# A change to a kernel

A Trainium2 kernel in raw Bass. Each change is traced through the code before it is run; then its result is given, and at the end why.

## The inputs

From the reference program:

~~~python
kernel_name = 'mk_gnn_resnorm_d4_gnn_r64_be6ec7'
~~~

The reference program's inputs, by name, type and shape:

~~~text
x: float32 [50000, 128]
src: int32 [12500]
dst: int32 [12500]
edge_attr_128: float32 [12500, 128]
edge_type_8: int32 [12500]
L0_gnn_W1: float32 [384, 128]
L0_gnn_b1: float32 [128]
L0_gnn_W2: float32 [128, 128]
L0_gnn_b2: float32 [128]
L0_gnn_U1: float32 [256, 128]
L0_gnn_ub1: float32 [128]
L0_gnn_U2: float32 [128, 128]
L0_gnn_ub2: float32 [128]
L0_gnn_gamma: float32 [128]
L0_gnn_beta: float32 [128]
L1_gnn_W: float32 [128, 256]
L1_gnn_b: float32 [128]
L2_gnn_W_rel: float32 [8, 128, 128]
L2_gnn_W_self_w: float32 [128, 128]
L2_gnn_W_self_b: float32 [128]
L3_gnn_W1: float32 [256, 128]
L3_gnn_b1: float32 [128]
L3_gnn_W2: float32 [128, 1]
L3_gnn_b2: float32 [1]
L3_gnn_Wl: float32 [128, 128]
L3_gnn_bl: float32 [128]
~~~

## The kernel

This version passes the check below. Parts that the changes do not touch are left out, as marked.

~~~python
import concourse.bass as bass
from concourse import mybir
from contextlib import ExitStack
F32, BF16, I32, U32 = mybir.dt.float32, mybir.dt.bfloat16, mybir.dt.int32, mybir.dt.uint32
ALU = mybir.AluOpType
ACT = mybir.ActivationFunctionType
N, E, D, R = 50000, 12500, 128, 8
P, T = 125, 4
B = P * T
G = E // B
AW = 132
SINK = B
EPS = 1e-5
TABLES = "natural_log_exp_and_others"
Q = N // G // B
# ... lines 16 to 24 left out
class Banks:
    def __init__(self, m, products, read):
        self.m, self.K, self.read = m, products, read
        self.of = [k % 3 for k in range(products)]
# ... lines 29 to 32 left out
    def free(self, eng, g, k):
        before = max(n for n in range(k - self.K, k) if self.of[n % self.K] == self.of[k])
        if not (isinstance(g, int) and self.K * g + before < 0):
            eng.wait_ge(self.read, self.K * g + before + 1)
def index(ap):
    return bass.IndirectOffsetOnAxis(ap=ap, axis=0)
# ... lines 39 to 42 left out
def allocate(nc, m, ctx, prefix):
    m.spent, m.fresh = m.spent + m.fresh, []
    def sb(name, shape, dt=F32):
        return ctx.enter_context(nc.sbuf_tensor(f"{prefix}_{name}", shape, dt))
# ... lines 47 to 49 left out
    def pool_sem(name):
        return m.ctx.enter_context(nc.semaphore(f"{prefix}_{name}"))
# ... lines 52 to 70 left out
        sb, sem, pool_sem = allocate(nc, m, ctx, "setup")
# ... lines 72 to 147 left out
            pe.wait_ge(raw_in, 48)
            pe.wait_ge(made, 10)
            for i in range(3):
                nc.tensor.transpose(m.pm[0][:, i * D:(i + 1) * D], raw[:, i, :], m.ident[:, :]).then_inc(turned, 1)
class Dedupe:
    def __init__(self, nc, m, sb, sem, lead, width):
# ... lines 154 to 160 stand in the diff
        self.split_part, self.split_done = sem("split_part"), sem("split_done")
        if lead:
            self.early = sb("early", [P, T, P], BF16)
            self.off = sb("off", [P, T])
            self.lidx = [sb(f"lidx{i}", [P, T], U32) for i in range(2)]
            self.early_done, self.cnt_mm = sem("early_done"), sem("cnt_mm")
            self.off_done, self.lidx_done = sem("off_done"), sem("lidx_done")
    def dve_same(self, dve, g, par, ids):
        nc, m = self.nc, self.m
        if self.lead:
            dve.wait_ge(self.lidx_done, g)
# ... lines 172 to 196 stand in the diff
        nc, m = self.nc, self.m
        dve.wait_ge(self.lidx_done, g)
        nc.vector.tensor_tensor(self.off[:, :], m.sink[:, :], self.key[:, :], ALU.subtract).then_inc(self.off_done, 1)
        dve.wait_ge(self.cnt_mm, g + 1)
        dve.wait_ge(self.off_done, 3 * g + 1)
        nc.vector.scalar_tensor_tensor(self.off[:, :], m.pz[0:P, 0:T], 0.5, self.off[:, :], ALU.is_gt,
                                       ALU.mult).then_inc(self.off_done, 1)
        dve.wait_ge(self.off_done, 3 * g + 2)
        nc.vector.tensor_tensor(self.off[:, :], self.off[:, :], self.key[:, :], ALU.add).then_inc(self.off_done, 1)
        dve.wait_ge(self.off_done, 3 * g + 3)
        dve.wait_ge(stored, nth(16, g, par) - 16)
        if not (isinstance(g, int) and g < 2):
# ... lines 209 to 211 left out
    def upper(x):
        return x.bitcast(BF16).rearrange("p t (n h) -> p t n h", h=2)[:, :, :, 1]
    def pool_split(self, pool, g, msg):
        nc = self.nc
        pool.wait_ge(self.sum_mm, g)
        nc.gpsimd.tensor_tensor(self.rest[0][:, :, :], msg, self.upper(msg), ALU.subtract).then_inc(self.split_part, 1)
# ... lines 218 to 224 stand in the diff
        pe.wait_ge(self.sum_copied, 2 * g)
        parts = [self.upper(x) for x in (msg, self.rest[0][:, :, :], self.rest[1][:, :, :])]
        for i in range(T):
# ... lines 228 to 234 stand in the diff
        act.wait_ge(self.sum_mm, g + 1)
        for i in range(2):
            self.nc.scalar.copy(dst[:, 2 * i:2 * i + 2, 0:self.width],
                                self.m.pa[i][0:P, 0:2 * AW].rearrange("p (c n) -> p c n", c=2)[:, :, 0:self.width]
                                ).then_inc(self.sum_copied, 1)
def act_softplus(nc, act, exp_done, n, z, buf, bias):
# ... lines 241 to 247 left out
def edges_mlp(nc, m, a):
    with ExitStack() as ctx:
        sb, sem, pool_sem = allocate(nc, m, ctx, "p0")
# ... lines 251 to 254 left out
        xT = [sb(f"xT{i}", [128, B]) for i in range(7)]
        hid = sb("hid", [128, B])
        dhid = [[sb(f"dhid{i}{q}", [128, B]) for q in range(Q)] for i in range(2)]
        msg = sb("msg", [P, T, AW])
# ... lines 259 to 268 left out
        t_done, t_copied = sem("t_done"), sem("t_copied")
        mm_done, mm_read = sem("mm_done"), sem("mm_read")
        exp_done, ln_done, low_done, prepared = sem("exp_done"), sem("ln_done"), sem("low_done"), sem("prepared")
        sp_began, pool_began = sem("sp_began"), sem("pool_began")
        dd = Dedupe(nc, m, sb, sem, lead=True, width=AW)
        J, K = 7, 10
# ... lines 275 to 283 left out
        def _(sp):
# ... lines 285 to 287 left out
            def load(g, par):
                until(src_in[par], nth(64, g, par) - 64)
                until(dst_in[par], nth(64, g, par) - 64)
                if not (isinstance(g, int) and g < 2):
                    until(dd.same_done, g - 1)
                    until(t_done, J * (g - 1))
# ... lines 294 to 297 left out
                sp.dma_start(dd.krow[par][:, :], a["src"][bass.ds(B * g, B)].partition_broadcast(P)
# ... lines 299 to 303 left out
            def store(g, par, more=True):
# ... lines 305 to 316 left out
                until(dd.lidx_done, g + 1)
                sp.dma_start(m.lead[0][bass.ds(g, 1), :, :].rearrange("g p n -> (g p) n"),
                             dd.lidx[par][:, :].bitcast(I32)).then_inc(lead_stored[par], 16)
# ... lines 320 to 338 left out
        def _(pool):
            clear_spent(pool, m)
            def gather(g, par):
                pool.wait_ge(ids_in[par], nth(48, g, par))
                pool.wait_ge(x_stored[par], nth(16, g, par) - 16)
                if not (isinstance(g, int) and g < 2):
                    pool.wait_ge(t_done, J * (g - 1))
                settled(pool, pool_began)
                for s, got in ((0, src_in), (1, dst_in)):
                    for j in range(T):
                        k = T * s + j
                        pool.indirect_dma_start(out=gx[par][:, k, :], out_offset=None, in_=a["x"][:, :],
                                                in_offset=index(ids[par][:, k:k + 1].bitcast(U32))
                                                ).then_inc(got[par], 16)
            def scatter(g, par):
                pool.wait_ge(dd.lidx_done, g + 1)
                pool.wait_ge(dd.sum_copied, 2 * (g + 1))
                pool.wait_ge(summed, 64 * g)
                settled(pool, pool_began)
                for j in range(T):
                    pool.indirect_dma_start(out=m.table[0][:, :], out_offset=index(dd.lidx[par][:, j:j + 1]),
                                            in_=out[par][:, j, :], in_offset=None, compute_op=ALU.add
                                            ).then_inc(summed, 16)
            def split(g):
                pool.wait_ge(mm_read, K * g + 4 + 1)
                dd.pool_split(pool, g, msg[:, :, :])
            def turn(g, par, more=True):
                split(g)
                if more:
                    gather(g + 2, par)
                scatter(g, par)
# ... lines 370 to 372 left out
            turn(0, 0)
            with pool.Fori(1, G - 2, 2) as g:
                turn(g, 1)
                turn(g + 1, 0)
            turn(G - 2, 1, False)
            turn(G - 1, 0, False)
            pool.wait_ge(summed, 64 * G)
        @block.tensor
        def _(pe):
            def turn(g, par, k, tiles):
                pe.wait_ge(t_copied, J * g + k + 1)
                bank = m.pt[(par * J + k) % 2]
                for j in range(T):
                    last = nc.tensor.transpose(bank[:, j * P:(j + 1) * P], tiles(j), m.ident[0:P, 0:P])
                last.then_inc(t_done, 1)
            def node_hidden(g, k):
                q = NODE[k]
                pe.wait_ge(t_copied, J * g + 3 + q + 3)
                banks.free(pe, g, k)
                nc.tensor.matmul(banks.bank(k)[:, 0:B], m.u1[:, 0, :], xT[3 + q][:, :], start=True,
                                 stop=True).then_inc(mm_done, 1)
            def node_output(g, par, q):
# ... lines 395 to 397 left out
                nc.tensor.matmul(banks.bank(6 + q)[:, 0:B], m.u2[:, :], dhid[par][q][:, :], start=True,
                                 stop=True).then_inc(mm_done, 1)
            def first_turns(g, par):
                pe.wait_ge(src_in[par], nth(64, g, par))
                turn(g, par, 0, lambda j: gx[par][:, j, :])
                pe.wait_ge(dst_in[par], nth(64, g, par))
                turn(g, par, 1, lambda j: gx[par][:, T + j, :])
                pe.wait_ge(ea_in[par], nth(16, g, par))
                turn(g, par, 2, lambda j: ea[par][:, j, :])
                pe.wait_ge(dx_in[par], nth(32, g, par))
                turn(g, par, 3, lambda j: dx[par][:, j, :])
            def step(g, par):
                pe.wait_ge(t_copied, J * g + 2 + 3)
                banks.free(pe, g, 0)
                for c in range(3):
                    last = nc.tensor.matmul(banks.bank(0)[:, 0:B], m.w1[:, c, :], xT[c][:, :], start=(c == 0),
                                            stop=(c == 2))
                last.then_inc(mm_done, 1)
                turn(g, par, 4, lambda j: dx[par][:, T + j, :])
                node_hidden(g, 1)
                turn(g, par, 5, lambda j: dx[par][:, 2 * T + j, :])
# ... lines 419 to 425 stand in the diff
                nc.tensor.matmul(banks.bank(4)[0:P, :], m.ones3[:, 0:P], m.b2row[:, :], start=True, stop=False)
                for j in range(T):
                    last = nc.tensor.matmul(banks.bank(4)[0:P, j * D:(j + 1) * D], hid[:, j * P:(j + 1) * P], m.w2[:, :],
                                            start=False, stop=(j == T - 1))
                last.then_inc(mm_done, 1)
                node_hidden(g, 5)
                if not (isinstance(g, int) and g == G - 1):
# ... lines 433 to 444 stand in the diff
            act.sem_inc(t_copied, 2)
            def copy(g, par, k):
                act.wait_ge(t_done, J * g + k + 1)
                if not (isinstance(g, int) and g == 0):
                    used = 0 if k < 3 else [n for n in NODE if NODE[n] == k - 3][0]
                    act.wait_ge(mm_done, K * (g - 1) + used + 1)
                nc.scalar.copy(xT[k][:, :], m.pt[(par * J + k) % 2][:, 0:B]).then_inc(t_copied, 1)
            def softplus(g, k, buf, bias):
                act.wait_ge(mm_done, K * g + k + 1)
                act_softplus(nc, act, exp_done, 5 * g + HID[k] + 1, banks.bank(k)[:, 0:B], buf, bias
                             ).then_inc(ln_done, 1)
            def sums(g, par):
                if not (isinstance(g, int) and g < 2):
                    act.wait_ge(summed, 64 * (g - 1))
                dd.act_sum(act, g, out[par])
            def step(g, par):
                if not (isinstance(g, int) and g == 0):
                    act.wait_ge(mm_done, K * (g - 1) + 4 + 1)
                softplus(g, 0, hid[:, :], m.b_b1)
                act.wait_ge(h_stored[par], nth(64, g, par) - 64)
                copy(g, par, 4)
                softplus(g, 1, dhid[par][0][:, :], m.b_ub1)
                copy(g, par, 5)
                softplus(g, 2, dhid[par][1][:, :], m.b_ub1)
                copy(g, par, 6)
                if not (isinstance(g, int) and g == 0):
# ... lines 471 to 473 left out
                if not (isinstance(g, int) and g == G - 1):
                    for k in range(4):
                        copy(g + 1, 1 - par, k)
            for k in range(4):
                copy(0, 0, k)
# ... lines 479 to 481 left out
        def _(dve):
            nc.vector.memset(msg[:, :, D:AW], 0.0).then_inc(prepared, 1)
            dve.wait_ge(prepared, 1)
            nc.vector.memset(msg[:, :, D:D + 1], 1.0).then_inc(prepared, 1)
            def finish(g, k, buf, bias):
                dve.wait_ge(ln_done, 5 * g + HID[k] + 1)
                dve_softplus(nc, dve, low_done, 5 * g + HID[k] + 1, banks.bank(k)[:, 0:B], buf, bias
                             ).then_inc(mm_read, 1)
            def step(g, par):
# ... lines 491 to 494 left out
                dve.wait_ge(mm_done, K * g + 5)
                dve.wait_ge(dd.sum_mm, g)
                nc.vector.tensor_copy(msg[:, :, 0:D], banks.bank(4)[0:P, :].rearrange("p (t n) -> p t n", t=T)
                                      ).then_inc(mm_read, 1)
                dve.wait_ge(ids_in[par], nth(48, g, par))
                dd.dve_same(dve, g, par, ids[par][:, 0:T])
                finish(g, 5, dhid[par][3][:, :], m.b_ub1)
                for q in range(Q):
                    if q == 3:
                        dd.dve_lead(dve, g, par, lead_stored[par], summed)
                    dve.wait_ge(mm_done, K * g + 7 + q)
                    nc.vector.bn_stats(m.stats[:, bass.ds(Q * g + q, 1), :].rearrange("p a b -> p (a b)"),
                                       banks.bank(6 + q)[:, 0:B]).then_inc(mm_read, 1)
            each_step(dve, step)
def nodes_mlp(nc, m, a):
    with ExitStack() as ctx:
        sb, sem, pool_sem = allocate(nc, m, ctx, "p1")
# ... lines 512 to 515 left out
        xT = [sb(f"xT{i}", [128, B]) for i in range(4)]
        h1 = [[sb(f"h1{i}{e}", [128, B]) for e in range(2)] for i in range(2)]
        h0 = sb("h0", [128, B])
# ... lines 519 to 526 left out
        t_done, t_copied = sem("t_done"), sem("t_copied")
        mm_done, mm_read = sem("mm_done"), sem("mm_read")
# ... lines 529 to 532 left out
        J, K = 4, 5
# ... lines 534 to 538 left out
        def _(sp):
# ... lines 540 to 542 left out
            def load(g, par):
                if not (isinstance(g, int) and g < 2):
                    until(ga_in[par], nth(128, g, par) - 128)
                    until(t_done, J * (g - 1))
# ... lines 547 to 578 left out
        def _(pool):
            clear_spent(pool, m)
            def step(g, par):
                pool.wait_ge(ids_in[par], nth(32, g, par))
                if not (isinstance(g, int) and g < 2):
                    pool.wait_ge(t_done, J * (g - 1))
                    pool.wait_ge(deg_done, g - 1)
                settled(pool, pool_began)
                for k in range(2 * T):
                    pool.indirect_dma_start(out=ga[par][:, k, :], out_offset=None, in_=m.table[0][:, :],
                                            in_offset=index(ids[par][:, k:k + 1].bitcast(U32))).then_inc(ga_in[par], 16)
# ... lines 590 to 605 left out
        def _(pe):
            def turn(g, k, tiles):
                pe.wait_ge(t_copied, J * g + k + 1)
                for j in range(T):
                    last = nc.tensor.transpose(m.pt[k % 2][:, j * P:(j + 1) * P], tiles(j), m.ident[0:P, 0:P])
                last.then_inc(t_done, 1)
            def hidden(g, k, x, sums=None):
                banks.free(pe, g, k)
                last = nc.tensor.matmul(banks.bank(k)[:, 0:B], m.u1[:, 0, :], xT[x][:, :], start=True, stop=sums is None)
                if sums is not None:
                    last = nc.tensor.matmul(banks.bank(k)[:, 0:B], m.u1[:, 1, :], xT[sums][:, :], start=False, stop=True)
                last.then_inc(mm_done, 1)
            def output(g, k, hid):
# ... lines 619 to 623 left out
                last.then_inc(mm_done, 1)
# ... lines 625 to 633 left out
            def step(g, par):
                pe.wait_ge(xs_in[par], nth(16, g, par))
                turn(g, 0, lambda j: xs[par][:, j, :])
                pe.wait_ge(ga_in[par], nth(128, g, par))
                turn(g, 1, lambda j: ga[par][:, j, 0:D])
                pe.wait_ge(t_copied, J * g + 0 + 3)
                hidden(g, 0, 0)
                turn(g, 2, lambda j: xs[par][:, T + j, :])
                pe.wait_ge(t_copied, J * g + 1 + 3)
                hidden(g, 1, 0, 1)
                turn(g, 3, lambda j: ga[par][:, T + j, 0:D])
                pe.wait_ge(t_copied, J * g + 3 + 3)
                hidden(g, 2, 2, 3)
                if not (isinstance(g, int) and g == 0):
# ... lines 648 to 653 left out
        def _(act):
            nc.scalar.preload_act_table_set(TABLES)
            act.sem_inc(t_copied, 2)
            def copy(g, k):
                act.wait_ge(t_done, J * g + k + 1)
                act.wait_ge(mm_done, K * g)
                nc.scalar.copy(xT[k][:, :], m.pt[k % 2][:, 0:B]).then_inc(t_copied, 1)
            def softplus(g, k, buf):
                act.wait_ge(mm_done, K * g + k + 1)
                act_softplus(nc, act, exp_done, 3 * g + k + 1, banks.bank(k)[:, 0:B], buf, m.b_ub1).then_inc(ln_done, 1)
            def step(g, par):
                copy(g, 0)
                copy(g, 1)
                softplus(g, 0, h0[:, :])
                act.wait_ge(h_stored[par], nth(32, g, par) - 32)
                copy(g, 2)
                softplus(g, 1, h1[par][0][:, :])
                copy(g, 3)
# ... lines 672 to 674 left out
        def _(dve):
            def finish(g, k, buf):
                dve.wait_ge(ln_done, 3 * g + k + 1)
                dve_softplus(nc, dve, low_done, 3 * g + k + 1, banks.bank(k)[:, 0:B], buf, m.b_ub1).then_inc(mm_read, 1)
# ... lines 679 to 682 left out
            def step(g, par):
# ... lines 684 to 688 left out
                if not (isinstance(g, int) and g == 0):
# ... lines 690 to 695 left out
                dve.wait_ge(mm_done, K * g + 4)
                nc.vector.tensor_copy(base[:, :, :], u0).then_inc(mm_read, 1)
                dve.wait_ge(mm_done, K * g + 5)
# ... lines 699 to 705 left out
        sb, sem, pool_sem = allocate(nc, m, ctx, "bn")
# ... lines 707 to 763 left out
def layers(nc, m, a, phase, out):
    plan = dense_plan(phase)
    S = len(plan)
    with ExitStack() as ctx:
        sb, sem, pool_sem = allocate(nc, m, ctx, f"l{phase}")
        ends = [("end", e) for e in range(2)]
        nodes = [("node", s, l) for s in range(S) for l in (3, 2, 1, 0)]
        if S == 2:
            units = [ends[0]] + nodes[0:4] + [ends[1]] + nodes[4:8]
        elif S == 1:
            units = ends + nodes
        else:
            units = ends
        U = len(units)
        def turns_of(u):
# ... lines 779 to 802 stand in the diff
                    if late:
                        order += late.pop(0)
        if late:
            order += late.pop(0)
# ... lines 807 to 815 stand in the diff
        ids = [sb(f"ids{i}", [P, 2 * T], I32) for i in range(2)]
        xs = [sb(f"xs{i}", [P, 2 * T, D]) for i in range(2)]
        xo = [sb(f"xo{i}", [P, 2 * T, D]) for i in range(2)]
        if phase > 1:
            ga = [sb(f"ga{i}", [P, 2 * T, AW]) for i in range(2)]
            factor = sb("factor", [P, 2, 2 * T])
        if phase in (2, 4):
            deg = [sb(f"deg{i}", [P, 2 * T]) for i in range(2)]
        if phase == 1:
            hs = [[sb(f"hs{i}{e}", [128, B]) for e in range(2)] for i in range(2)]
# ... lines 826 to 829 left out
        if phase == 3:
            hid = sb("hid", [128, B])
# ... lines 832 to 834 left out
        xT = {t: sb(f"xT{i}", [128, B]) for i, t in enumerate(jobs)}
        if phase < 4:
            if phase > 1:
                msg = sb("msg", [P, T, AW])
            sums = [sb(f"sums{i}", [P, T, AW]) for i in range(2)]
        rows = [sb(f"rows{i}", [P, 2 * T], I32) for i in range(2)]
        st, mv = sb("st", [P, U, T, 6]), sb("mv", [P, U, T, 2])
        logv, rstd, bias = (sb(x, [P, U, T]) for x in ("logv", "rstd", "bias"))
# ... lines 843 to 848 left out
        nx_in = [sem(f"nx_in{i}") for i in range(2)] if S else None
        n_stored = [sem(f"n_stored{i}") for i in range(2)] if S else None
# ... lines 851 to 853 left out
        t_done, t_copied = sem("t_done"), sem("t_copied")
        mm_done, mm_read = sem("mm_done"), sem("mm_read")
# ... lines 856 to 862 left out
        dd = Dedupe(nc, m, sb, sem, lead=(phase == 2), width=width) if phase < 4 else None
# ... lines 864 to 882 left out
        def message(par):
            return xo[par][:, T:2 * T, :] if phase == 1 else msg[:, :, :]
        def count(seq, item, g):
            return len(seq) * g + seq.index(item) + 1
        def read(item, g):
            return K * g + prods.index(item) + 1 if item in prods else J * g + jobs.index(item) + 3
        def bank_of(item):
            return banks.bank(prods.index(item))
        def nodes_wait(eng, g, par, u):
            p = slot_par(u[1], par)
            if S == 2:
# ... lines 894 to 898 left out
        def _(sp):
# ... lines 900 to 906 left out
            def load(g, par):
                if not (isinstance(g, int) and g < 2):
                    until(mm_read, read(("end", 1), g - 2))
                    if phase < 4:
                        until(dd.same_done, g - 1)
# ... lines 912 to 915 left out
                if phase < 4:
                    keys = a["dst" if phase == 2 else "src"]
                    sp.dma_start(dd.krow[par][:, :], keys[bass.ds(B * g, B)].partition_broadcast(P)
# ... lines 919 to 928 left out
            def load_rows(g, par):
                if phase == 2:
                    return
                if not (isinstance(g, int) and g < 2):
                    until(summed, (128 if phase == 4 else 64) * (g - 1))
                for e in range(2 if phase == 4 else 1):
                    sp.dma_start(rows[par][:, T * e:T * (e + 1)], whole(m.lead[e], g)).then_inc(rows_in[par], 16)
# ... lines 936 to 939 left out
            def store_nodes(g, s, par):
                if phase == 1:
                    at = (g - 2, 1) if s == 0 else (g - 1, 0)
                elif isinstance(g, int) and g < 3:
                    at = {2: ((G - 2, 1), (G - 1, 0), (G - 1, 1)), 3: tuple((G - 3 + i, 2) for i in range(3))}[phase][g]
                else:
                    at = (g - 3, phase)
                until(x_done, count(normed, ("node", s, 3), g))
                if phase > 1 or not (isinstance(g, int) and (g < 1 or (g < 2 and s == 0))):
                    p = slot_par(s, par)
                    sp.dma_start(whole(oq[at[1]], at[0]), flat(m.xb[4][1 - p][:, :, :])).then_inc(n_stored[p], 16)
                else:
                    sp.sem_inc(n_stored[slot_par(s, par)], 16)
            def step(g, par, nodes_next, load_next):
# ... lines 954 to 959 left out
                if S == 2:
# ... lines 961 to 964 left out
                until(x_done, count(normed, ("end", 1), g))
                if phase < 4:
                    sp.dma_start(whole(m.state[phase], g), flat(xo[par][:, :, :])).then_inc(x_stored[par], 16)
                if S:
                    store_nodes(g, S - 1, par)
                    next_nodes(S - 1)
                if phase == 2:
                    until(dd.lidx_done, g + 1)
                    sp.dma_start(whole(m.lead[1], g), dd.lidx[par][:, :].bitcast(I32)).then_inc(lead_stored[par], 16)
                if not (isinstance(g, int) and (g == 0 or g == G - 1)):
                    load_rows(g + 1, 1 - par)
            ahead = 2 if S == 1 else 1
# ... lines 977 to 980 left out
            for g in range(ahead if S else 0):
                for s in range(S):
                    load_nodes(g, s, g % 2)
            def one(g, par):
                nodes_next = ahead if S and g + ahead < G else None
# ... lines 986 to 988 left out
            with sp.Fori(4, G - 3, 2) as g:
                step(g, 0, ahead if S else None, True)
                step(g + 1, 1, ahead if S else None, True)
# ... lines 992 to 998 left out
            for p in range(2 if S else 0):
                sp.wait_ge(n_stored[p], 16 * sum(slot_par(s, g % 2) == p for g in range(G) for s in range(S)))
# ... lines 1001 to 1003 left out
        def _(pool):
            clear_spent(pool, m)
            def gather(g, par, e):
                pool.wait_ge(ids_in[par], nth(IDS, g, par))
                if not (isinstance(g, int) and g < 2):
                    pool.wait_ge(mm_read, read(("end", 1), g - 2))
                settled(pool, pool_began)
                for k in range(T * e, T * e + T):
                    pool.indirect_dma_start(out=ga[par][:, k, :], out_offset=None, in_=m.table[phase - 1][:, :],
                                            in_offset=index(ids[par][:, k:k + 1].bitcast(U32))).then_inc(ga_in[par], 16)
            def scatter(g, par):
                pool.wait_ge(dd.sum_copied, 2 * (g + 1))
                if phase == 2:
                    pool.wait_ge(dd.lidx_done, g + 1)
# ... lines 1018 to 1021 left out
                for j in range(T):
                    at = dd.lidx[par][:, j:j + 1] if phase == 2 else rows[par][:, j:j + 1].bitcast(U32)
                    pool.indirect_dma_start(out=m.table[phase][:, :], out_offset=index(at), in_=sums[par][:, j, :],
                                            in_offset=None, compute_op=ALU.add).then_inc(summed, 16)
            def finals(g, par, e):
                pool.wait_ge(x_done, count(normed, ("end", e), g))
# ... lines 1028 to 1030 left out
                for k in range(T * e, T * e + T):
                    pool.indirect_dma_start(out=out[:, :], out_offset=index(rows[par][:, k:k + 1].bitcast(U32)),
                                            in_=xo[par][:, k, :], in_offset=None, bounds_check=N - 1,
                                            oob_is_err=False).then_inc(summed, 16)
            def split(g, par):
                if phase == 1:
                    pool.wait_ge(x_done, count(normed, ("end", 1), g))
                    dd.pool_split(pool, g, xo[par][:, T:2 * T, :])
                else:
                    pool.wait_ge(msg_done, g + 1)
                    dd.pool_split(pool, g, msg[:, :, :])
            def turn(g, par, more=True):
                if phase == 4:
                    for e in range(2):
                        finals(g - 1, 1 - par, e)
                        if more:
                            gather(g + 2, par, e)
                    return
                split(g - 1, 1 - par)
                scatter(g - 1, 1 - par)
                if phase > 1 and more:
                    gather(g + 2, par, 0)
                    gather(g + 2, par, 1)
# ... lines 1054 to 1057 left out
            turn(1, 1)
            turn(2, 0)
            with pool.Fori(3, G - 2, 2) as g:
                turn(g, 1)
                turn(g + 1, 0)
            turn(G - 2, 1, False)
            turn(G - 1, 0, False)
# ... lines 1065 to 1073 left out
        def _(pe):
            def turn(g, par, job):
                kind, u = job
                if kind == "msg":
                    pe.wait_ge(x_done, count(normed, ("end", u), g))
                    tiles = xo[par][:, T * u:T * (u + 1), :]
                elif kind == "sum":
                    pe.wait_ge(pre_done, g + 1)
                    tiles = ga[par][:, T * u[1]:T * (u[1] + 1), 0:D]
                elif kind == "emb":
                    pe.wait_ge(pre_done, g + 1)
                    tiles = emb[:, T * u[1]:T * (u[1] + 1), :]
                else:
                    if u[0] == "end":
                        pe.wait_ge(xs_in[par], nth(XS, g, par))
                    elif u[1] == 0:
                        if not (isinstance(g, int) and g == 0):
                            pe.wait_ge(x_done, count(normed, ("node", S - 1, u[2] - 1), g - 1))
                    else:
                        pe.wait_ge(x_done, count(normed, ("node", 0, u[2] - 1), g))
                    tiles = x_of(u, par)[0]
                pe.wait_ge(t_copied, J * g + jobs.index(job) + 1)
                bank = m.pt[(par * J + jobs.index(job)) % 2]
                for j in range(T):
                    last = nc.tensor.transpose(bank[:, j * P:(j + 1) * P], tiles[:, j, :], m.ident[0:P, 0:P])
                last.then_inc(t_done, 1)
            def product(g, item):
                banks.free(pe, g, prods.index(item))
                return bank_of(item)
            def y(g, par, u):
                l = layer_of(u)
                if l == 0:
                    if u[0] == "end":
                        pe.wait_ge(xs_in[par], nth(XS, g, par))
                        lhs = hs[par][u[1]]
                    else:
                        nodes_wait(pe, g, par, u)
                        lhs = m.hb[slot_par(u[1], par)]
                    pairs = [(lhs, m.u2s[:, :])]
                else:
                    w = {1: m.l1w[:, 0, :], 2: m.l2w[:, :], 3: m.wl[:, :]}[l]
                    pairs = [(xT[t], m.l1w[:, 1, :] if t[0] == "sum" else w) for t in turns_of(u)]
                    pe.wait_ge(t_copied, read(turns_of(u)[-1], g))
# ... lines 1117 to 1119 left out
                for i, (lhs, w) in enumerate(pairs):
                    for j in range(T):
                        last = nc.tensor.matmul(bank[0:P, j * D:(j + 1) * D], lhs[:, j * P:(j + 1) * P], w,
                                                start=False, stop=(i == len(pairs) - 1 and j == T - 1))
                last.then_inc(mm_done, 1)
            def step(g, par):
# ... lines 1126 to 1137 stand in the diff
                        bank = product(g, ("rel", j, h))
                        nc.tensor.matmul(bank[0:P, :], xT[("msg", 0)][:, j * P:(j + 1) * P],
                                         m.wrel[:, 4 * h:4 * h + 4, :].rearrange("p r n -> p (r n)"),
                                         start=True, stop=True).then_inc(mm_done, 1)
                    elif kind == "z":
                        pe.wait_ge(t_copied, read(("msg", 1), g))
                        bank = product(g, ("z",))
                        for e in range(2):
                            last = nc.tensor.matmul(bank[:, 0:B], m.v1[:, e, :], xT[("msg", e)][:, :], start=(e == 0),
                                                    stop=(e == 1))
                        last.then_inc(mm_done, 1)
                    elif kind == "logit":
                        pe.wait_ge(mm_read, read(("z",), g))
                        pe.wait_ge(gate_arg, g)
                        for j in range(T):
# ... lines 1153 to 1165 stand in the diff
                act.wait_ge(bias_done, U * g + n + 1)
                for j in range(T):
                    last = nc.scalar.activation(o[:, j, :], o[:, j, :], ACT.Identity, bias=bias[:, n, j:j + 1],
                                                scale=rstd[:, n, j:j + 1])
                last.then_inc(x_done, 1)
# ... lines 1171 to 1182 stand in the diff
                        nc.scalar.activation(logv[:, n, :], mv[:, n, :, 1], ACT.Ln, bias=m.eps[0:P, :]).then_inc(log_done, 1)
                        act.wait_ge(log_done, U * g + n + 1)
                        nc.scalar.activation(rstd[:, n, :], logv[:, n, :], ACT.Exp, scale=-0.5).then_inc(rstd_done, 1)
                    elif kind == "norm":
                        norm(g, par, arg[0])
                    elif kind == "last" and not (isinstance(g, int) and g == 0):
                        norm(g - 1, 1 - par, units[-1])
                    elif kind == "logit":
                        act.wait_ge(gate_arg, g + 1)
                        nc.scalar.activation(gate[:, :], gate[:, :], ACT.Exp, scale=-1.0).then_inc(gate_exp, 1)
                    elif kind == "sum" and not (isinstance(g, int) and g == 0):
                        copy_sums(g - 1, 1 - par)
            def copy_sums(g, par):
                if not (isinstance(g, int) and g < 2):
                    act.wait_ge(summed, 64 * (g - 1))
                dd.act_sum(act, g, sums[par])
# ... lines 1199 to 1204 stand in the diff
            if phase < 4:
                copy_sums(G - 1, 0)
        @block.vector
        def _(dve):
            if phase in (2, 3):
                nc.vector.memset(msg[:, :, D:AW], 0.0).then_inc(msg_part, 1)
                dve.wait_ge(msg_part, 1)
            if phase == 2:
                nc.vector.memset(msg[:, :, D:D + 1], 1.0).then_inc(msg_part, 1)
# ... lines 1214 to 1216 left out
            def prepare(g, par):
# ... lines 1218 to 1237 left out
                elif phase == 3:
# ... lines 1239 to 1241 left out
                elif phase == 4:
# ... lines 1243 to 1248 left out
                    dve.wait_ge(t_done, J * g)
# ... lines 1250 to 1257 left out
            def y(g, par, u):
# ... lines 1259 to 1261 left out
                dve.wait_ge(mm_done, count(prods, u, g))
                if u[0] == "end":
                    dve.wait_ge(xs_in[par], nth(XS, g, par))
                    dve.wait_ge(x_stored[par], nth(16, g, par) - 16) if phase < 4 else None
                    if phase == 4 and not (isinstance(g, int) and g < 2):
                        dve.wait_ge(summed, 128 * (g - 1))
                    if phase == 1 and not (isinstance(g, int) and g < 2):
                        dve.wait_ge(dd.sum_mm, g - 1)
                else:
                    if u[2] == 0:
                        nodes_wait(dve, g, par, u)
                    if u[2] == 3:
                        if S == 2:
# ... lines 1275 to 1277 left out
                    else:
                        if u[1] == 0:
                            dve.wait_ge(t_done, J * g)
                        else:
                            dve.wait_ge(t_done, count(jobs, ("x", ("node", 0, u[2] + 1)), g))
# ... lines 1283 to 1291 left out
                        dve.wait_ge(y_part, 2 * g + u[1] + 1)
                    nc.vector.scalar_tensor_tensor(o, bank, 0.0, x, ALU.max, ALU.add).then_inc(mm_read, 1)
            def norm(g, u):
                n = units.index(u)
                dve.wait_ge(rstd_done, U * g + n + 1)
                nc.vector.scalar_tensor_tensor(bias[:, n, :], mv[:, n, :, 0], -1.0, rstd[:, n, :], ALU.mult,
                                               ALU.mult).then_inc(bias_done, 1)
            def step(g, par):
                for kind, *arg in order:
                    if kind == "sum":
                        if phase == 2:
                            dve.wait_ge(ids_in[par], nth(IDS, g, par))
                            nc.vector.tensor_copy(kindf[:, :], kinds[par][:, :]).then_inc(msg_part, 1)
                            dve.wait_ge(msg_part, 5 * g + 3)
                            nc.vector.tensor_tensor(kmask[:, :, :], kindf[:, :].unsqueeze(2).to_broadcast([P, T, R]),
                                                    m.relation[:, :].unsqueeze(1).to_broadcast([P, T, R]),
                                                    ALU.is_equal).then_inc(msg_part, 1)
                            dve.wait_ge(msg_part, 5 * g + 4)
                    elif kind == "same":
                        dve.wait_ge(ids_in[par], nth(IDS, g, par))
                        dd.dve_same(dve, g, par, ids[par][:, T:2 * T] if phase == 2 else ids[par][:, 0:T])
                    elif kind == "lead":
                        if phase == 2:
                            dd.dve_lead(dve, g, par, lead_stored[par], summed)
                    elif kind == "y":
                        y(g, par, arg[0])
                    elif kind == "stat":
                        u, n = arg[0], units.index(arg[0])
# ... lines 1320 to 1324 left out
                        dve.wait_ge(st_done, U * g + n + 1)
# ... lines 1326 to 1329 left out
                    elif kind == "norm":
                        norm(g, arg[0])
                    elif kind == "bias":
                        norm(g, units[-1])
                    elif kind == "prepare" and not (isinstance(g, int) and g == G - 1):
                        dve.wait_ge(mm_read, read(("end", 1), g))
                        prepare(g + 1, 1 - par)
                    elif kind == "rel":
                        j, h = arg
                        item = ("rel", j, h)
                        bank = bank_of(item)[0:P, :].rearrange("p (r n) -> p r n", r=4)
                        dve.wait_ge(mm_done, count(prods, item, g))
# ... lines 1342 to 1349 left out
                        if h == 1:
                            dve.wait_ge(mm_read, read(item, g))
                            if j == 0:
                                dve.wait_ge(dd.sum_mm, g)
                            ins = nc.vector.tensor_reduce(msg[:, j, 0:D], prod[j % 2][:, :, :].rearrange("p r n -> p n r"),
                                                          mybir.AxisListType.X, ALU.add)
                            ins.then_inc(msg_done if j == T - 1 else msg_part, 1)
                    elif kind == "z":
                        bank = bank_of(("z",))[:, 0:B]
                        dve.wait_ge(mm_done, count(prods, ("z",), g))
                        dve.wait_ge(logit_mm, g)
                        nc.vector.tensor_scalar(hid[:, :], bank, m.b_v1, 0.0, ALU.add, ALU.max).then_inc(mm_read, 1)
                    elif kind == "logit":
# ... lines 1363 to 1365 left out
                    elif kind == "weigh":
                        dve.wait_ge(gate_exp, g + 1)
                        dve.wait_ge(dd.sum_mm, g)
# ... lines 1369 to 1372 left out
                        nc.vector.tensor_copy(msg[:, :, D], gate[:, :])
                        dve.wait_ge(x_done, count(normed, ("end", 1), g))
                        for j in range(T):
                            last = nc.vector.tensor_scalar(msg[:, j, 0:D], xo[par][:, T + j, :], gate[:, j:j + 1], None,
# ... lines 1377 to 1380 left out
def drain(nc, m, out):
    with ExitStack() as ctx:
        sb, sem, pool_sem = allocate(nc, m, ctx, "dr")
        units = [(t, l) for t in range(3) for l in range(3, t, -1)]
        xT = [sb(f"xT{i}", [128, B]) for i in range(len(units))]
        st, mv = sb("st", [P, T, 6]), sb("mv", [P, T, 2])
        logv, rstd = sb("logv", [P, T]), sb("rstd", [P, T])
        t_done, t_copied, mm_done, y_done = sem("t_done"), sem("t_copied"), sem("mm_done"), sem("y_done")
# ... lines 1389 to 1396 left out
        def _(sp):
            for n, (t, l) in enumerate(units):
# ... lines 1399 to 1404 left out
        def _(pe):
            for n, (t, l) in enumerate(units):
                bank = m.pt[n % 2]
# ... lines 1408 to 1411 left out
                last.then_inc(t_done, 1)
                pe.wait_ge(t_copied, n + 1)
# ... lines 1414 to 1416 left out
                for j in range(T):
                    last = nc.tensor.matmul(bank[0:P, j * D:(j + 1) * D], xT[n][:, j * P:(j + 1) * P], w, start=False,
                                            stop=(j == T - 1))
                last.then_inc(mm_done, 1)
        @block.scalar
        def _(act):
            nc.scalar.preload_act_table_set(TABLES)
            for n, (t, l) in enumerate(units):
                act.wait_ge(t_done, n + 1)
                nc.scalar.copy(xT[n][:, :], m.pt[n % 2][:, 0:B]).then_inc(t_copied, 1)
# ... lines 1427 to 1431 left out
        def _(dve):
            for n, (t, l) in enumerate(units):
                x, o = x_of(t, l)
                bank = m.pm[n % 2][0:P, :].rearrange("p (t n) -> p t n", t=T)
                dve.wait_ge(mm_done, n + 1)
# ... lines 1437 to 1457 left out
def program(nc, a, out):
# ... lines 1459 to 1461 left out
    with ExitStack() as ctx:
        m.ctx = ctx
        sb, sem, pool_sem = allocate(nc, m, ctx, "all")
# ... lines 1465 to 1467 left out
        m.before = sb("before", [P, P], BF16)
# ... lines 1469 to 1478 left out
        m.hb = [sb(f"hb{i}", [128, B]) for i in range(2)]
# ... lines 1480 to 1483 left out
        m.pt = [ctx.enter_context(nc.psum_tensor(f"pt{i}", [128, 512], F32)) for i in range(2)]
# ... lines 1485 to 1488 left out
        def dram(name, shape, dt=F32):
            return nc.dram_tensor(name, shape, dt, kind=KIND).ap()
        m.table = [dram(f"table{i}", (N + SINK, AW)) for i in range(4)]
        m.state = [dram(f"state{i}", (G, P, 2 * T * D)) for i in range(4)]
        m.hidden = dram("hidden", (Q * G, 128, B))
        m.slot_hidden = dram("slot_hidden", (2 * G, 128, B))
        m.lead = [dram(f"lead{i}", (G, P, T), I32) for i in range(2)]
# ... lines 1496 to 1500 left out
        for phase in (1, 2, 3):
# ... lines 1502 to 1509 left out
def kernel(**inputs):
# ... lines 1511 to 1516 left out
    for name in _INS:
        arr = _np.ascontiguousarray(inputs[name])
        arrays[f"in_{name}"] = arr
        args[name] = nc.dram_tensor(f"in_{name}", arr.shape, _mybir.dt.from_np(arr.dtype), kind="ExternalInput").ap()
    out = nc.dram_tensor("out_0", (N, D), _mybir.dt.float32, kind="ExternalOutput").ap()
# ... lines 1522 to 1524 left out
~~~

## The check

Each version is built for the chip and then run in the instruction-level simulator with its race detector on. The run must end, and the outputs must be finite and agree with the reference within bounds. A version can fail by a data race, a semaphore race, a deadlock, NaN or inf, wrong values, a read of memory that it has not written, or a refusal by the build. The simulator fills memory that was never written with NaN and refuses most reads of bytes that still belong to an earlier tile.

## Change 1, to the kernel above

~~~diff
--- before.py
+++ after.py
@@ -154,7 +154,7 @@
         self.nc, self.m, self.lead, self.width = nc, m, lead, width
         self.krow = [sb(f"krow{i}", [P, B], I32) for i in range(2)]
         self.key = sb("key", [P, T])
-        self.same = sb("same", [P, T, B], BF16)
+        self.same = [sb(f"same{i}", [P, T, B], BF16) for i in range(2)]
         self.rest = [sb(f"rest{i}", [P, T, width]) for i in range(2)]
         self.key_done, self.same_done = sem("key_done"), sem("same_done")
         self.sum_mm, self.sum_copied = sem("sum_mm"), sem("sum_copied")
@@ -172,25 +172,26 @@
         dve.wait_ge(self.same_done, g)
         nc.vector.tensor_copy(self.key[:, :], ids).then_inc(self.key_done, 1)
         dve.wait_ge(self.key_done, g + 1)
-        dve.wait_ge(self.sum_mm, g)
+        if not (isinstance(g, int) and g < 2):
+            dve.wait_ge(self.sum_mm, g - 1)
         for j in range(T):
-            last = nc.vector.tensor_scalar(self.same[:, j, :], self.krow[par][:, :], self.key[:, j:j + 1], None,
+            last = nc.vector.tensor_scalar(self.same[par][:, j, :], self.krow[par][:, :], self.key[:, j:j + 1], None,
                                            ALU.is_equal)
         last.then_inc(self.same_done, 1)
         if self.lead:
             dve.wait_ge(self.same_done, g + 1)
             dve.wait_ge(self.cnt_mm, g)
             for j in range(T):
-                last = nc.vector.tensor_tensor(self.early[:, j, :], self.same[:, j, j * P:(j + 1) * P],
+                last = nc.vector.tensor_tensor(self.early[:, j, :], self.same[par][:, j, j * P:(j + 1) * P],
                                                m.before[:, :], ALU.mult)
             last.then_inc(self.early_done, 1)
-    def pe_count(self, pe, g):
+    def pe_count(self, pe, g, par):
         nc, m = self.nc, self.m
         pe.wait_ge(self.early_done, g + 1)
         pe.wait_ge(self.lidx_done, g)
         for i in range(T):
             for j in range(i + 1):
-                lhs = self.early[:, i, :] if i == j else self.same[:, j, i * P:(i + 1) * P]
+                lhs = self.early[:, i, :] if i == j else self.same[par][:, j, i * P:(i + 1) * P]
                 last = nc.tensor.matmul(m.pz[0:P, i:i + 1], lhs, m.onesb[0:P, 0:1], start=(j == 0), stop=(j == i))
         last.then_inc(self.cnt_mm, 1)
     def dve_lead(self, dve, g, par, stored, summed):
@@ -218,7 +219,7 @@
         pool.wait_ge(self.split_part, g + 1)
         nc.gpsimd.tensor_tensor(self.rest[1][:, :, :], self.rest[0][:, :, :], self.upper(self.rest[0][:, :, :]),
                                 ALU.subtract).then_inc(self.split_done, 1)
-    def pe_sum(self, pe, g, msg):
+    def pe_sum(self, pe, g, par, msg):
         nc, m, w = self.nc, self.m, self.width
         pe.wait_ge(self.same_done, g + 1)
         pe.wait_ge(self.split_done, g + 1)
@@ -228,7 +229,7 @@
             for j in range(T):
                 for n, x in enumerate(parts):
                     last = nc.tensor.matmul(m.pa[i // 2][0:P, (i % 2) * AW:(i % 2) * AW + w],
-                                            self.same[:, j, i * P:(i + 1) * P], x[:, j, :],
+                                            self.same[par][:, j, i * P:(i + 1) * P], x[:, j, :],
                                             start=(j + n == 0), stop=(j == T - 1 and n == 2))
         last.then_inc(self.sum_mm, 1)
     def act_sum(self, act, g, dst):
@@ -419,7 +420,7 @@
                 node_hidden(g, 2)
                 turn(g, par, 6, lambda j: dx[par][:, 3 * T + j, :])
                 if not (isinstance(g, int) and g == 0):
-                    dd.pe_sum(pe, g - 1, msg[:, :, :])
+                    dd.pe_sum(pe, g - 1, 1 - par, msg[:, :, :])
                 node_hidden(g, 3)
                 pe.wait_ge(mm_read, K * g + 0 + 1)
                 banks.free(pe, g, 4)
@@ -433,12 +434,12 @@
                     first_turns(g + 1, 1 - par)
                 node_output(g, par, 0)
                 node_output(g, par, 1)
-                dd.pe_count(pe, g)
+                dd.pe_count(pe, g, par)
                 node_output(g, par, 2)
                 node_output(g, par, 3)
             first_turns(0, 0)
             each_step(pe, step)
-            dd.pe_sum(pe, G - 1, msg[:, :, :])
+            dd.pe_sum(pe, G - 1, 0, msg[:, :, :])
         @block.scalar
         def _(act):
             nc.scalar.preload_act_table_set(TABLES)
@@ -779,24 +780,27 @@
             if u[0] == "node":
                 return [("x", u)] if u[2] else []
             return {1: [], 2: [("x", u), ("sum", u)], 3: [("x", u)], 4: [("emb", u)]}[phase]
-        order, jobs = [], []
+        order = []
         summing = 3 if S == 2 else 2
         late = {1: [], 2: [[("turn", ("msg", 0))]] + [[("rel", j, h)] for j in range(T) for h in range(2)],
                 3: [[("turn", ("msg", 0)), ("turn", ("msg", 1))], [("z",)], [("logit",)], [("weigh",)]],
                 4: []}[phase]
-        order += [("turn", t) for t in turns_of(units[0])]
-        if S:
-            order += [("last",)]
+        if not S:
+            order += [("turn", t) for t in turns_of(units[0])]
         for n, u in enumerate(units):
             if n + 1 < U:
                 order += [("turn", t) for t in turns_of(units[n + 1])]
+            elif S:
+                order += [("ahead",)]
+            if n == 0 and S:
+                order += [("last",)]
             order += [("y", u)]
             if n:
                 order += [("norm", units[n - 1])]
             order += [("stat", u)]
             if phase < 4:
-                order += {0: [("sum",)], 1: [("same",)]}.get(n - summing, [])
-            if phase > 1 and n == min(U - 1, 3):
+                order += [p for at, p in ((0, ("same",)), (summing, ("sum",)), (3, ("count",)), (4, ("lead",))) if at == n]
+            if phase > 1 and n == 1:
                 order += [("prepare",)]
             if n >= 2:
                 for _ in range(2 if phase == 2 else 1):
@@ -807,9 +811,8 @@
         order += [("bias",)] if S else [("norm", units[-1])]
         for piece in late:
             order += piece
-        order += [("count",), ("lead",)]
-        jobs = [t for kind, *t in order if kind == "turn"]
-        jobs = [t[0] for t in jobs]
+        early = turns_of(units[0]) if S else []
+        jobs = early + [p[1] for p in order if p[0] == "turn"]
         prods = [p[1] if p[0] == "y" else p for p in order if p[0] in ("y", "rel", "z")]
         J, K = max(len(jobs), 1), len(prods)
         normed = units
@@ -1126,12 +1129,15 @@
                 for kind, *arg in order:
                     if kind == "turn":
                         turn(g, par, arg[0])
+                    elif kind == "ahead" and not (isinstance(g, int) and g == G - 1):
+                        for job in early:
+                            turn(g + 1, 1 - par, job)
                     elif kind == "y":
                         y(g, par, arg[0])
                     elif kind == "count" and phase == 2:
-                        dd.pe_count(pe, g)
+                        dd.pe_count(pe, g, par)
                     elif kind == "sum" and not (isinstance(g, int) and g == 0):
-                        dd.pe_sum(pe, g - 1, message(1 - par))
+                        dd.pe_sum(pe, g - 1, 1 - par, message(1 - par))
                     elif kind == "rel":
                         j, h = arg
                         pe.wait_ge(t_copied, read(("msg", 0), g))
@@ -1153,13 +1159,22 @@
                             last = nc.tensor.matmul(m.pz[0:P, j:j + 1], hid[:, j * P:(j + 1) * P], m.v2[:, :],
                                                     start=True, stop=True)
                         last.then_inc(logit_mm, 1)
+            for job in early:
+                turn(0, 0, job)
             each_step(pe, step)
             if phase < 4:
-                dd.pe_sum(pe, G - 1, message(0))
+                dd.pe_sum(pe, G - 1, 0, message(0))
         @block.scalar
         def _(act):
             nc.scalar.preload_act_table_set(TABLES)
             act.sem_inc(t_copied, 2)
+            def copy(g, par, job):
+                k = jobs.index(job)
+                act.wait_ge(t_done, J * g + k + 1)
+                if not (isinstance(g, int) and g == 0):
+                    user = job[1] if job[0] != "msg" else ("z",) if phase == 3 else prods[-1]
+                    act.wait_ge(mm_done, count(prods, user, g - 1))
+                nc.scalar.copy(xT[job][:, :], m.pt[(par * J + k) % 2][:, 0:B]).then_inc(t_copied, 1)
             def norm(g, par, u):
                 n = units.index(u)
                 o = x_of(u, par)[1]
@@ -1171,12 +1186,10 @@
             def step(g, par):
                 for kind, *arg in order:
                     if kind == "turn":
-                        k = jobs.index(arg[0])
-                        act.wait_ge(t_done, J * g + k + 1)
-                        if not (isinstance(g, int) and g == 0):
-                            user = arg[0][1] if arg[0][0] != "msg" else ("z",) if phase == 3 else prods[-1]
-                            act.wait_ge(mm_done, count(prods, user, g - 1))
-                        nc.scalar.copy(xT[arg[0]][:, :], m.pt[(par * J + k) % 2][:, 0:B]).then_inc(t_copied, 1)
+                        copy(g, par, arg[0])
+                    elif kind == "ahead" and not (isinstance(g, int) and g == G - 1):
+                        for job in early:
+                            copy(g + 1, 1 - par, job)
                     elif kind == "stat":
                         n = units.index(arg[0])
                         act.wait_ge(mv_done, U * g + n + 1)
@@ -1199,6 +1212,8 @@
             if phase == 1:
                 for i in range(2):
                     nc.scalar.copy(sums[i][:, :, D:AW], m.zero[0:P, 0:T * (AW - D)].rearrange("p (t n) -> p t n", t=T))
+            for job in early:
+                copy(0, 0, job)
             each_step(act, step)
             if S:
                 norm(G - 1, 0, units[-1])
~~~

### Trace

1. Hunks in order.
- `same` becomes a list of two [P,T,B] BF16 buffers (4*500*2 = 4000 bytes each).
- `dve_same`, `pe_count` and `pe_sum` index it by `par`. The wait `sum_mm >= g` becomes `sum_mm >= g-1`, skipped for g < 2.
- `edges_mlp` passes parities.
- `layers` order: for S > 0 the first unit's turns leave the step and come back as `ahead` near its end. `last` moves behind unit 1's turns. `same` moves to n=0, `sum` stays at `summing`, `count` goes to n=3, `lead` to n=4 and `prepare` to n=1.
- `jobs` becomes `early` plus the ordered turns.
- PE and ACT gain prologues and `ahead` branches. ACT gets `copy`.

2. Buffer `same`. `dve_same(g)` overwrites what g-2 used. `sum_mm >= g-1` means sums 0..g-2 are done: g=2 needs 1, g=24 needs 23. `pe_count(g-2)` also reads it. `dve_same(g-1)` already waited for `cnt_mm >= g-1`, which covers that count. Phase 0 and phase 2 both have this wait under `lead`.

3. Parities. G = 12500/500 = 25, so the last g is 24 with parity 0, and `pe_sum(pe, G - 1, 0, ...)` agrees. Inside a step, g-1 has parity `1 - par`. Each matmul operand is still a bf16 SBUF slice, and the shapes do not change.

4. Space. Growth is 4000 bytes per partition. The large buffers of phase 0 (`xT` 14000, `dhid` 16000, double `gx` and `dx` about 24.6 KB) stay far from 208 KiB.

5. Order for phase 2. The `store_nodes` formulas use S=1 there, so the units are end0, end1, n3, n2, n1, n0.
- n=0: turns of end1, last, y end0, stat, same.
- n=1: turn n3, y end1, norm end0, stat, prepare.
- n=2: turn n2, y n3, norm end1, stat, sum, turn msg0, rel 0 0.
- n=3: turn n1, y n2, norm, stat, count, two rels.
- n=4: y n1, norm, stat, lead, two rels.
- n=5: ahead, y n0, norm, stat, two rels; then bias and one rel.

6. Does `ahead` run after every other turn of its step? msg0 is popped at n=2 and the last `x` turn is at n=3, so yes. Eight jobs give J=8, and the early ones hold indices 0 and 1 of the next step. PE for g=0 uses sequence 0,1 in the prologue, then 2..7, then 8,9 as `turn(1, 1, job)`. Phase 3 has J=7: sequence 7g+k has the parity of `par*7+k`, so `m.pt` alternates.

7. `t_copied` starts at 2. Sequence s waits for s+1, so copy s-2 is done and its bank is free. ACT copies in the same order. `copy(g+1, ...)` waits for `count(prods, user, g)`, which covers the old `xT` reader. For g=0 this is y(end0) of step 0, issued at n=0.

8. Can `ahead` deadlock? PE needs `pre_done >= g+2`, raised by `prepare(g+1)` at DVE n=1. The gather for g+1 stands in Pool `turn(g-1)`, behind `split(g-2)` and `scatter(g-2)`. Those need `act_sum(g-2)`, made in ACT step g-1. All of it precedes step g. The prologue's `prepare(0, 0)` and first gathers are left out. No cycle shows.

9. `last`. At n=0 ACT first copies end1's jobs, which need `xs_in` and `pre_done`. In phase 1 the n0l3 turn needs `x_done` of (node,1,2) from g-1, normed in the previous step. Neither needs `last` first.

10. `count` and `lead`. `pe_count(g)` waits for `early_done >= g+1`, given at DVE n=0, and for `lidx_done >= g`. `dve_lead(g)` at n=4 waits for `cnt_mm >= g+1`, from PE n=3. `key` is rewritten in step g+1 after `lidx_done >= g+1`. `pz` is therefore never written during a read.

11. `msg_part` starts at 2 and gains 5 a step: kindf, kmask, and three of the four h=1 reductions. `sum` still precedes the first rel, so the values 5g+3 and 5g+4 hold.

12. Moving `same` before `sum` on DVE raises a question about everything else that leaned on `same_done`. The SP `load(g)` waits `until(mm_read, read(("end", 1), g - 2))` and `until(dd.same_done, g - 1)`, then refills the [par] inputs. On DVE, `sum` does `dve.wait_ge(ids_in[par], nth(IDS, g, par))` and `nc.vector.tensor_copy(kindf[:, :], kinds[par][:, :])`. So `kinds[par]` arrives by a DMA counted in `ids_in`, evidently in `load`.

13. Before the change, `sum` was at n=2 and `same` at n=3. `same_done >= g-1` therefore came after the `kinds` read of step g-2. With g=2, the second clause needed `same_done >= 1`, raised at n=3 of step 0, behind the kindf copy.

14. Now, for g=2, `same_done` reaches 1 at n=0 of step 0, and `mm_read` for end1 is raised at n=1. The kindf copy of step 0 comes at n=2, behind `y` n3, its stat and the new `prepare`, which waits for gathers. Both printed waits of `load(2, 0)` can pass while `kinds[0]` is unread. The DMA then writes what DVE has yet to read. A middle case, load(10) against step 8, is the same.

15. Does another SP wait close this? `load_next` is consumed in the omitted lines at the top of SP `step`, ahead of `until(x_done, count(normed, ("end", 1), g))`. Even that `x_done` comes from ACT and does not follow the kindf copy. The later waits of SP step g-1 concern g-1 only. Lines 912 to 915 and 919 to 928 are left out; a wait on `msg_part` or `msg_done` there would close it, but none is printed. The completion semaphore is the ordering a DMA offers, and here the reader's completion is what SP lacks.

16. Other inputs in `load`: `ids` and `xs` are used by gathers, `same`, and the y of end1, all covered. `krow` is covered by `same_done`. `deg` is presumably used by `prepare(g+1)`, before end1 of g+1 is read. Only `kinds` is exposed.

17. Weighing. Double buffering, job numbering and the `ahead` path hold. The remaining fault is the phase 2 refill of `kinds[par]` against the DVE copy to `kindf`, which lost its cover when `same` moved ahead of `sum`. Forecast: a data race, with doubt left by the omitted load lines.

Verdict before the run: it fails with a data race (chance of passing: 40 in 100).

### Result

The version failed with a data race.

~~~text
RaceCondition: Single-core race (core 0)
READ(l2_kinds0) without proper synchronization with prior op WRITE(l2_kinds0) that updates l2_ids_in0 to 128, but this READ only waited on l2_ids_in0 >= 64. The prior op is SDMA packets on HWDGE queue of SP (qSPDynamicHW) engines 0,1,2,3,4 (#942 on engine 0).
Prior Instruction I-6912 :  SP DMACopy out=[dt.int32@l2_kinds0_set:[[4, 125], [1, 4], [1, 1]]] in=[dt.int32@in_edge_type_8_set+1000:[[1, 125], [125, 4], [1, 1]]] queue=qSPDynamicHW mode=Copy oob_is_err=True cce_op=AluOpType.bypass single_packet=False ant_dge_precooked=True  update:S[l2_ids_in0]+=16
Current Instruction I-9339 : DVE TensorCopy wait:S[l2_ids_in0]>=64 out=[dt.float32@l2_kindf_set:[[4, 125], [1, 4]]] in=[dt.int32@l2_kinds0_set:[[4, 125], [1, 4]]]  update:S[l2_msg_part]++1
~~~

## Trying a fix

Steps 12 to 14 found this fault: `kinds[0]` is refilled by `load(2, 0)`, which lifts `l2_ids_in0` to 128, while step 0's copy to `kindf` waited only for 64. A repair must make SP wait for that copy's `msg_part` count, 5(g-2)+3.

~~~diff
--- before.py
+++ after.py
@@ -911,4 +911,6 @@
                 if not (isinstance(g, int) and g < 2):
                     until(mm_read, read(("end", 1), g - 2))
+                    if phase == 2:
+                        until(msg_part, 5 * (g - 2) + 3)
                     if phase < 4:
                         until(dd.same_done, g - 1)
~~~

For g=2 the refill waits for `msg_part` 3: two memsets and the copy. DVE waits for that count before `kmask`, so every later increment is ordered behind it. The new risk is a deadlock: SP now waits for n=2 of step g-2, but the printed waits before that point need only earlier SP work. The unprinted place of the load and a race hidden elsewhere by the first report leave some doubt; a pass is likely. Chance of passing: 85 in 100.

The patched version passed the check.

The run confirms that no race or deadlock is left in the check; no chip ran the patched version. The wait orders the refill behind its reader, so it cures the fault and keeps the change whole. It gives up issuing the refill, and what SP issues behind it, before that copy. "A repair must make SP wait" is too strong: placing the `kindf` copy and its `msg_part` wait ahead of `dd.dve_same` would also serve.

## Why change 1 failed

The deciding rule comes from the code: a guard covers a reader only if its increment follows that read. Before the change `same` stood behind `sum` on DVE, so the guard `until(dd.same_done, g - 1)` protected the types without naming their reader. A chip would be exposed too: here no semaphore wait orders DVE's copy before SP's DMA, and the DMA could replace the types of g=0 with those of g=2.

The trace in hindsight. The forecast was right, and steps 12 to 14 decided it. Step 5 errs in one detail, without effect on the verdict: the ninth piece, the last rel, is popped by the `if late:` after the loop, so it stands before `bias` and not after it. Recounted and holding: `same_done >= 1` for g=2; `msg_part` starts at 2 and gains 5 a step; J=8 for phase 2.

Steps 12 and 15 rested on left-out lines for the DMA into `kinds`, the place of `load_next` and a possible further wait. The result settles the first and the last: the DMA is counted in `l2_ids_in0`, and no wait closes the race. Step 15 looks at the waits of SP step g-1 and misses `until(dd.lidx_done, g + 1)` at the end of each phase 2 step. `dve_lead` at n=4 follows the kindf copy, so a `load(2, 0)` issued in SP step 1 would have been covered by that wait of step 0. The race shows that `load(2, 0)` is issued before it. Step 5 inferred S=1. Step 8 left the prologue open; the patched version, which keeps the `ahead` path, passed the check. Step 16 guessed the use of `deg`.

To carry over. When an instruction group that raises a semaphore is moved earlier in a schedule, list every buffer whose refill waits on that semaphore, and check that each reader of those buffers still comes before the increment, or that the refill waits for that reader in another way.
